# A change to a kernel

A Trainium2 kernel in Tile for eight cores. Each change is traced through the code before it is run; then its result is given, and at the end why.

## The inputs

From the reference program:

~~~python
kernel_name = 'mk_seq_postln_d1_jaxref_r8_d3b959'
~~~

The reference program's inputs, by name, type and shape, before any split over the cores:

~~~text
L0_attn_x: bfloat16 [16, 512, 128]
L0_attn_wq: bfloat16 [128, 1024]
L0_attn_wk_down: bfloat16 [128, 64]
L0_attn_wv_down: bfloat16 [128, 64]
L0_attn_wk_up: bfloat16 [32, 128]
L0_attn_wv_up: bfloat16 [32, 128]
L0_attn_wo: bfloat16 [1024, 128]
L0_ffn_w1_w: bfloat16 [512, 128]
L0_ffn_w1_s: bfloat16 [512]
L0_ffn_w2_w: bfloat16 [512, 128]
L0_ffn_w2_s: bfloat16 [512]
L0_ffn_h1_w: bfloat16 [512, 512]
L0_ffn_h1_s: bfloat16 [512]
L0_ffn_h2_w: bfloat16 [512, 512]
L0_ffn_h2_s: bfloat16 [512]
L0_ffn_w3_w: bfloat16 [128, 512]
L0_ffn_w3_s: bfloat16 [128]
~~~

## The kernel

This version passes the check below.

~~~python
import concourse.bass as bass
import concourse.tile as tile
from concourse import mybir
from concourse.libnrt import (
    PhysicalAddress,
    get_dma_mask_from_physical,
    logical_to_physical_core_id,
)
from concourse.masks import make_identity
BF = mybir.dt.bfloat16
F32 = mybir.dt.float32
ACT = mybir.ActivationFunctionType
ALU = mybir.AluOpType
ET = mybir.EngineType
X = mybir.AxisListType.X
def input_shard_spec():
    return {"L0_attn_x": (("core_a", "core_b", "hbm"), None, None)}
def kernel(tc, ins, outs):
    nc = tc.nc
    out = outs[0]
    x = ins["L0_attn_x"]
    B, T, D, H, G, L = 2, 512, 128, 8, 2, 32
    SC = 128 ** -0.5
    from contextlib import ExitStack
    with ExitStack() as es:
        cp = es.enter_context(tc.tile_pool(name="const", bufs=1))
        wk = es.enter_context(tc.tile_pool(name="work", bufs=2))
        big = es.enter_context(tc.tile_pool(name="big", bufs=2, space=bass.MemoryType.PSUM))
        sm = es.enter_context(tc.tile_pool(name="sm", bufs=4, space=bass.MemoryType.PSUM))
        def ct(shape, dt, name):
            return cp.tile(shape, dt, name=name)
        x_nat = [ct([128, 4, 128], BF, f"xn{b}") for b in range(B)]
        wq = [ct([128, 512], BF, f"wq{g}") for g in range(G)]
        wku = ct([32, 128], BF, "wku")
        wvu = ct([32, 128], BF, "wvu")
        wkd = ct([128, 64], BF, "wkd")
        wvd = ct([128, 64], BF, "wvd")
        wo = ct([128, 8, 128], BF, "wo")
        w1 = ct([128, 4, 128], BF, "w1")
        w2 = ct([128, 4, 128], BF, "w2")
        h1 = ct([128, 4, 512], BF, "h1")
        h2 = ct([128, 4, 512], BF, "h2")
        w3 = ct([128, 512], BF, "w3")
        sc_bf = ct([128, 17], BF, "scbf")
        sy, sa = nc.sync, nc.scalar
        sy.dma_start(out=x_nat[0][:], in_=x[0].rearrange("(p t) d -> p t d", t=4))
        sa.dma_start(out=wkd[:], in_=ins["L0_attn_wk_down"][:, :])
        sy.dma_start(out=wq[0][:], in_=ins["L0_attn_wq"][:, 0:512])
        sa.dma_start(out=wku[:], in_=ins["L0_attn_wk_up"][:, :])
        sy.dma_start(out=wvd[:], in_=ins["L0_attn_wv_down"][:, :])
        sy.dma_start(out=wq[1][:], in_=ins["L0_attn_wq"][:, 512:1024])
        sy.dma_start(out=x_nat[1][:], in_=x[1].rearrange("(p t) d -> p t d", t=4))
        sy.dma_start(out=wvu[:], in_=ins["L0_attn_wv_up"][:, :])
        sy.dma_start(out=w1[:], in_=ins["L0_ffn_w1_w"].rearrange("(p t) i -> p t i", t=4))
        sy.dma_start(out=w2[:], in_=ins["L0_ffn_w2_w"].rearrange("(p t) i -> p t i", t=4))
        sy.dma_start(out=h1[:], in_=ins["L0_ffn_h1_w"].rearrange("(p t) i -> p t i", t=4))
        for k, nm in enumerate(["w1_s", "w2_s", "h1_s", "h2_s"]):
            sy.dma_start(out=sc_bf[:, 4 * k:4 * k + 4], in_=ins["L0_ffn_" + nm].rearrange("(p t) -> p t", t=4))
        sy.dma_start(out=sc_bf[:, 16:17], in_=ins["L0_ffn_w3_s"].rearrange("(p t) -> p t", t=1))
        sy.dma_start(out=wo[:], in_=ins["L0_attn_wo"].rearrange("(h e) m -> e h m", h=8))
        sy.dma_start(out=h2[:], in_=ins["L0_ffn_h2_w"].rearrange("(p t) i -> p t i", t=4))
        sy.dma_start(out=w3[:], in_=ins["L0_ffn_w3_w"][:, :])
        warm = ct([128, 512], BF, "warm")
        nc.vector.memset(warm[:], 0.0)
        ident = ct([128, 128], BF, "ident")
        make_identity(nc, ident[:])
        wps = sm.tile([128, 512], F32, name="wps", tag="sm")
        def keep_warm(n, w=128):
            for _ in range(n):
                nc.tensor.matmul(wps[:, 0:w], lhsT=warm[:, 0:128], rhs=warm[:, 0:w], start=True, stop=True)
        V = ct([128, B, 4, G, 33], BF, "V")
        nc.gpsimd.memset(V[:, :, :, :, 32:33], 1.0)
        nhalf = ct([128, 4], F32, "nhalf")
        nc.gpsimd.memset(nhalf[:], -0.5)
        s_f = ct([128, 17], F32, "sf")
        def evac(eng, dst, src):
            if eng == "a":
                nc.scalar.copy(dst, src)
            else:
                nc.vector.tensor_copy(dst, src)
        def transpose4(dst, srcs, np_=128, eng="v"):
            ps = sm.tile([128, 4, 128], BF, name="tp", tag="sm")
            for k, s in enumerate(srcs):
                nc.tensor.transpose(ps[:, k, 0:np_], s, ident[0:np_, 0:np_])
            evac(eng, dst, ps[:, 0:len(srcs), 0:np_])
        xT = [ct([128, 512], BF, f"xT{b}") for b in range(B)]
        def do_xT(b, engs="vv"):
            xv = xT[b][:].rearrange("d (p t) -> d t p", t=4)
            pss = [sm.tile([128, 2, 128], BF, name="tpx", tag="sm") for _ in range(2)]
            for t in range(4):
                nc.tensor.transpose(pss[t // 2][:, t % 2, :], x_nat[b][:, t, :], ident[:])
            for hf in range(2):
                evac(engs[hf], xv[:, 2 * hf:2 * hf + 2, :], pss[hf][:])
        wkdT = ct([32, G, 128], BF, "wkdT")
        Wk = ct([128, G, 128], BF, "Wk")
        def do_wkdT():
            ps = sm.tile([32, G, 128], BF, name="pswk", tag="sm")
            for g in range(G):
                nc.tensor.transpose(ps[:, g, :], wkd[:, 32 * g:32 * g + 32], ident[:])
            nc.vector.tensor_copy(wkdT[:], ps[:])
        def do_Wk(eng="v"):
            ps = sm.tile([128, G, 128], F32, name="psW", tag="sm")
            for g in range(G):
                nc.tensor.matmul(ps[:, g, :], lhsT=wkdT[:, g, :], rhs=wku[:], start=True, stop=True)
            evac(eng, Wk[:], ps[:])
        qT = [[ct([128, 4, 512], BF, "qT00")]]
        kT = [[ct([128, 512], BF, "kT00")]]
        def do_k(b, g, eng="v"):
            ps = sm.tile([128, 512], F32, name="psk", tag="sm")
            nc.tensor.matmul(ps[:], lhsT=Wk[:, g, :], rhs=xT[b][:], start=True, stop=True)
            evac(eng, kT[b][g][:], ps[:])
        def do_q(b, g, h, eng="v"):
            ps = sm.tile([128, 512], F32, name="psq", tag="sm")
            nc.tensor.matmul(ps[:], lhsT=wq[g][:, 128 * h:128 * h + 128], rhs=xT[b][:], start=True, stop=True)
            evac(eng, qT[b][g][:, h, :], ps[:])
        wqT = ct([128, 8, 128], BF, "wqT")
        wkuT = ct([128, 1, 32], BF, "wkuT")
        A = [ct([128, 128], BF, f"A{g}") for g in range(G)]
        wkr = ct([128, G, 4, 32], BF, "wkr")
        qa = {(b, g): ct([128, 512], BF, f"qa{b}{g}") for b, g in [(0, 1), (1, 0), (1, 1)]}
        kr = {k: ct([128, 512], BF, f"kr{k[0]}{k[1]}") for k in qa}
        def do_wqT(g, eng="v"):
            transpose4(wqT[:, 4 * g:4 * g + 4, :], [wq[g][:, 128 * k:128 * k + 128] for k in range(4)], eng=eng)
        def do_A(g, eng="v"):
            ps = sm.tile([128, 128], F32, name="psA", tag="sm")
            for h in range(4):
                nc.tensor.matmul(ps[:, 32 * h:32 * h + 32], lhsT=wqT[:, 4 * g + h, :], rhs=wkuT[:, 0, :], start=True, stop=True)
            evac(eng, A[g][:], ps[:])
        def do_kr(b, g, eng="v"):
            ps = sm.tile([128, 512], F32, name="psk", tag="sm")
            nc.tensor.matmul(ps[:], lhsT=wkr[:, g, :, :].rearrange("d c l -> d (c l)"), rhs=xT[b][:], start=True, stop=True)
            evac(eng, kr[b, g][:], ps[:])
        def do_qa(b, g, eng="v"):
            ps = sm.tile([128, 512], F32, name="psq", tag="sm")
            nc.tensor.matmul(ps[:], lhsT=A[g][:], rhs=xT[b][:], start=True, stop=True)
            evac(eng, qa[b, g][:], ps[:])
        def do_v(b):
            ps = sm.tile([128, 4, G, 32], F32, name="psv", tag="sm")
            for j in range(4):
                nc.tensor.matmul(ps[:, j, :, :].rearrange("p g l -> p (g l)"), lhsT=xT[b][:, 128 * j:128 * j + 128], rhs=wvd[:], start=True, stop=True)
            nc.vector.tensor_copy(V[:, b, :, :, 0:32], ps[:])
        ynT = [[ct([128, 512], BF, f"ynT{b}{g}") for g in range(G)] for b in range(B)]
        halves = [(b, g, hp) for b in range(B) for g in range(G) for hp in range(2)]
        WID = [512, 384, 384]
        P = {}
        def score(k, jj):
            b, g, hp = halves[k]
            if hp == 0:
                P[b, g, jj] = wk.tile([128, 4, WID[jj]], BF, name=f"P{jj}")
            pt = P[b, g, jj]
            ps = big.tile([128, 2, 512], F32, name="ps", tag="big")
            for j, o in ([(jj, 0)] if jj < 2 else [(2, 0), (3, 256)]):
                for c in range(2):
                    h = 2 * hp + c
                    if (b, g) == (0, 0):
                        lhsT, rhs = kT[b][g][:, 128 * j:128 * j + 128], qT[b][g][:, h, 128 * j:512]
                    else:
                        rows = slice(32 * h, 32 * h + 32)
                        lhsT, rhs = kr[b, g][rows, 128 * j:128 * j + 128], qa[b, g][rows, 128 * j:512]
                    nc.tensor.matmul(ps[:, c, o:o + 512 - 128 * j], lhsT=lhsT, rhs=rhs, start=True, stop=True)
            nc.scalar.activation(pt[:, 2 * hp:2 * hp + 2, :], ps[:, :, 0:WID[jj]], ACT.Exp, scale=SC)
            if jj < 2:
                v = pt[:, 2 * hp:2 * hp + 2, 0:128]
                pat = [[0, 2], [1, 128]]
                nc.gpsimd.affine_select(out=v, in_=v, pattern=pat, compare_op=ALU.is_ge, fill=0.0, base=0, channel_multiplier=-1)
            else:
                for o in (0, 256):
                    v = pt[:, 2 * hp:2 * hp + 2, o:o + 128]
                    nc.gpsimd.affine_select(out=v, in_=v, pattern=[[0, 2], [1, 128]], compare_op=ALU.is_ge, fill=0.0, base=0, channel_multiplier=-1)
        YN = {}
        YP = {}
        ND = {(k, r): 2 if k < 4 else 4 for k in range(7) for r in ((0, 1, 2), (3,))}
        def pv_mm(k, rows):
            b, g, hp = halves[k]
            if k not in YP:
                yb = sm.tile([128, 512], F32, name="yp", tag="sm")
                YP[k] = yb[:, 0:264].rearrange("p (i c l) -> p i c l", i=4, c=2), yb
            yp, yb = YP[k]
            for _ in range(ND.get((k, rows), 0)):
                nc.tensor.matmul(yb[:, 384:512], lhsT=warm[:, 0:128], rhs=warm[:, 0:128], start=True, stop=True)
            for i in rows:
                for c in range(2):
                    for j in range(i + 1):
                        jj = min(j, 2)
                        o = 128 * (i - j) + (256 if j == 3 else 0)
                        nc.tensor.matmul(yp[:, i, c, :], lhsT=P[b, g, jj][:, 2 * hp + c, o:o + 128],
                                         rhs=V[:, b, j, g, :], start=(j == 0), stop=(j == i))
        def pv_norm(k):
            b, g, hp = halves[k]
            if hp == 0:
                YN[b, g] = wk.tile([128, 4, 4, 32], BF, name="yn")
            yp = YP[k][0]
            rs = wk.tile([128, 4, 2, 1], F32, name="rs")
            nc.vector.reciprocal(rs[:], yp[:, :, :, 32:33])
            nc.vector.tensor_tensor(YN[b, g][:, :, 2 * hp:2 * hp + 2, :], yp[:, :, :, 0:32], rs[:].broadcast_to([128, 4, 2, 32]), ALU.mult)
        def pva(k):
            pv_mm(k, (0, 1, 2))
        def pvb(k):
            pv_mm(k, (3,))
            pv_norm(k)
        def pv(k):
            pva(k)
            pvb(k)
        def yT(b, g):
            tp = sm.tile([128, 4, 128], BF, name="tpy", tag="sm")
            for i in range(4):
                nc.tensor.transpose(tp[:, i, :], YN[b, g][:, i, :, :].rearrange("p h l -> p (h l)"), ident[:])
            nc.vector.tensor_copy(ynT[b][g][:], tp[:].rearrange("p i q -> p (i q)"))
        Bm = ct([128, G, 128], BF, "Bm")
        wvuT = ct([128, 1, 32], BF, "wvuT")
        def do_Bm0():
            transpose4(wvuT[:], [wvu[:]], 32)
        def do_Bm1():
            ps = sm.tile([128, G, 128], F32, name="psB", tag="sm")
            for g in range(G):
                for h in range(4):
                    nc.tensor.matmul(ps[32 * h:32 * h + 32, g, :], lhsT=wvuT[:, 0, :], rhs=wo[:, 4 * g + h, :], start=True, stop=True)
            nc.vector.tensor_copy(Bm[:], ps[:])
        def ln_stats(ps, n, how):
            st = wk.tile([128, 4, 6], F32, name="st")
            mv = wk.tile([128, 4, 2], F32, name="mv")
            rstd = wk.tile([128, 4], F32, name="rstd")
            ve = wk.tile([128, 4], F32, name="ve")
            for t in range(n):
                nc.vector.bn_stats(st[:, t, :], ps[:, t, :])
            for t in range(n):
                nc.vector.bn_aggr(mv[:, t, :], st[:, t, :])
            nc.vector.tensor_scalar(ve[:, 0:n], mv[:, 0:n, 1], 1e-5, None, ALU.add)
            if how == "pool":
                nc.gpsimd.tensor_tensor(rstd[:, 0:n], ve[:, 0:n], nhalf[:, 0:n], ALU.pow)
            else:
                nc.scalar.activation(rstd[:, 0:n], ve[:, 0:n], ACT.Sqrt)
                nc.vector.reciprocal(rstd[:, 0:n], rstd[:, 0:n])
            return ps, n, mv, rstd
        def ln_apply(dst, st):
            ps, n, mv, rstd = st
            for t in range(n):
                nc.vector.tensor_scalar(dst[:, t, :], ps[:, t, :], mv[:, t, 0:1], rstd[:, t:t + 1], ALU.subtract, ALU.mult)
        LN = {}
        z = [ct([128, 4, 128], BF, f"z{b}") for b in range(B)]
        zT = [ct([128, 4, 128], BF, f"zT{b}") for b in range(B)]
        PSO = {}
        def wo_mm(b, ts):
            if b not in PSO:
                PSO[b] = sm.tile([128, 4, 128], F32, name="pso", tag="sm")
            for t in ts:
                nc.tensor.matmul(PSO[b][:, t, :], lhsT=xT[b][:].rearrange("c (p t) -> c t p", t=4)[:, t, :], rhs=ident[:], start=True, stop=False)
                for g in range(G):
                    nc.tensor.matmul(PSO[b][:, t, :], lhsT=ynT[b][g][:].rearrange("c (p t) -> c t p", t=4)[:, t, :], rhs=Bm[:, g, :],
                                     start=False, stop=(g == 1))
        def wo_ln(b):
            LN[b] = ln_stats(PSO[b], 4, "pool")
        def do_zT(b, eng="v"):
            transpose4(zT[b][:], [z[b][:, t, :] for t in range(4)], eng=eng)
        w1T = ct([128, 4, 128], BF, "w1T")
        w2T = ct([128, 4, 128], BF, "w2T")
        h1T = ct([128, 4, 4, 128], BF, "h1T")
        h2T = ct([128, 4, 4, 128], BF, "h2T")
        w3T = ct([128, 4, 128], BF, "w3T")
        w3s = ct([128, 512], BF, "w3s")
        def do_scales():
            nc.gpsimd.tensor_copy(s_f[:], sc_bf[:])
            nc.gpsimd.tensor_scalar(w3s[:], w3[:], s_f[:, 16:17], None, ALU.mult)
        def do_w12(i, eng="v"):
            d, s = [(w1T, w1), (w2T, w2)][i]
            transpose4(d[:], [s[:, t, :] for t in range(4)], eng=eng)
        def do_h(hT, hn, ob, eng="v"):
            v = hn[:, ob, :].rearrange("o (p t) -> o t p", t=4)
            transpose4(hT[:, :, ob, :], [v[:, t, :] for t in range(4)], eng=eng)
        def do_w3(eng="v"):
            v = w3s[:].rearrange("o (p t) -> o t p", t=4)
            transpose4(w3T[:], [v[:, t, :] for t in range(4)], eng=eng)
        hA = [ct([128, 4, 512], BF, f"hA{b}") for b in range(B)]
        hB = [ct([128, 4, 512], BF, f"hB{b}") for b in range(B)]
        hC = [ct([128, 4, 512], BF, f"hC{b}") for b in range(B)]
        L0 = {}
        def ffn0_mm(b, t, pool):
            zz = zT[b][:].rearrange("d t p -> d (t p)")
            if pool is big:
                ps = big.tile([128, 2, 512], F32, name="pab", tag="big")
                pa, pb = ps[:, 0, :], ps[:, 1, :]
            else:
                pa = sm.tile([128, 512], F32, name="pa", tag="sm")[:]
                pb = sm.tile([128, 512], F32, name="pb", tag="sm")[:]
            nc.tensor.matmul(pa, lhsT=w1T[:, t, :], rhs=zz, start=True, stop=True)
            nc.tensor.matmul(pb, lhsT=w2T[:, t, :], rhs=zz, start=True, stop=True)
            g1 = wk.tile([128, 512], BF, name="g1")
            nc.scalar.activation(g1[:], pa, ACT.Silu, scale=s_f[:, t:t + 1])
            L0[b, t] = pb, g1
        def ffn0_gate(b, t):
            pb, g1 = L0[b, t]
            nc.vector.scalar_tensor_tensor(hA[b][:, t, :], pb, s_f[:, 4 + t:5 + t], g1[:], ALU.mult, ALU.mult)
        HP = {}
        def ffn_mm(b, src, hT, op):
            ps = HP[b, op] = big.tile([128, 2, 512], F32, name="psh", tag="big")
            for c in range(2):
                for t in range(4):
                    nc.tensor.matmul(ps[:, c, :], lhsT=hT[:, t, 2 * op + c, :], rhs=src[:, t, :], start=(t == 0), stop=(t == 3))
        def ffn_act(b, dst, so, op):
            for c in range(2):
                ob = 2 * op + c
                nc.scalar.activation(dst[:, ob, :], HP[b, op][:, c, :], ACT.Gelu, scale=s_f[:, so + ob:so + ob + 1])
        def ffn_s(b, src, dst, hT, so, c0, c1, obs):
            for ob in obs:
                ps = sm.tile([128, c1 - c0], F32, name="pss", tag="sm")
                for t in range(4):
                    nc.tensor.matmul(ps[:], lhsT=hT[:, t, ob, :], rhs=src[:, t, c0:c1], start=(t == 0), stop=(t == 3))
                nc.scalar.activation(dst[:, ob, c0:c1], ps[:], ACT.Gelu, scale=s_f[:, so + ob:so + ob + 1])
        def ffn_h(b, src, dst, hT, so, c0=0, c1=512, ops=(0, 1)):
            for op in ops:
                ps = big.tile([128, 2, 512], F32, name="psh", tag="big")
                for c in range(2):
                    ob = 2 * op + c
                    for t in range(4):
                        nc.tensor.matmul(ps[:, c, 0:c1 - c0], lhsT=hT[:, t, ob, :], rhs=src[:, t, c0:c1], start=(t == 0), stop=(t == 3))
                for c in range(2):
                    ob = 2 * op + c
                    nc.scalar.activation(dst[:, ob, c0:c1], ps[:, c, 0:c1 - c0], ACT.Gelu, scale=s_f[:, so + ob:so + ob + 1])
        ob_ = [ct([128, 4, 128], BF, f"o{b}") for b in range(B)]
        PS3 = {}
        def ffn3(b, t0, t1):
            ps = PS3[b, t0] = sm.tile([128, t1 - t0, 128], F32, name="ps3", tag="sm")
            for t in range(t0, t1):
                nc.tensor.matmul(ps[:, t - t0, :], lhsT=zT[b][:, t, :], rhs=ident[:], start=True, stop=False)
                for kb in range(4):
                    nc.tensor.matmul(ps[:, t - t0, :], lhsT=hC[b][:, kb, 128 * t:128 * t + 128], rhs=w3T[:, kb, :], start=False, stop=(kb == 3))
        def ln3(b, t0, t1, how):
            LN[b, t0] = ln_stats(PS3[b, t0], t1 - t0, how)
        recv = ct([128, B, 8, 512], BF, "recv")
        ov = out.rearrange("(r b) (p t) d -> b p r (t d)", b=B, t=4)
        chunks = [(0, 0, 512), (1, 0, 256), (1, 256, 512)]
        def gather(cc, cs):
            for arm in tc.SwitchCoreId([ET.Pool, ET.SP]):
                rank = arm.logical % 8
                base = arm.logical - rank
                par = arm.node_id_4 & 1
                if rank == 0:
                    n = 0
                    for r in range(1, 8):
                        n += bin(get_dma_mask_from_physical(
                            logical_to_physical_core_id(base + r, par, trn_type="TRN2"), arm.pa.phys)).count("1")
                    if cs[0] == 0:
                        cc.wait_entry_barrier(synchronizes=[recv[:]])
                    for c in cs:
                        b, f0, f1 = chunks[c]
                        nc.sync.dma_start(out=ov[b, :, 0, f0:f1], in_=ob_[b][:].rearrange("p t d -> p (t d)")[:, f0:f1])
                        cc.wait_inc(cc.sems[c], n, acquire=[recv[:, b, :, f0:f1]])
                        nc.sync.dma_start(out=ov[b, :, 1:8, f0:f1], in_=recv[:, b, 1:8, f0:f1])
                else:
                    tgt = PhysicalAddress.from_phys(logical_to_physical_core_id(base, par, trn_type="TRN2"))
                    mask = get_dma_mask_from_physical(arm.pa.phys, tgt.phys)
                    for c in cs:
                        b, f0, f1 = chunks[c]
                        cc.remote_dma(recv[:, b, rank, f0:f1], ob_[b][:].rearrange("p t d -> p (t d)")[:, f0:f1], remote_sem=cc.sems[c],
                                      pid=tgt.pnc, routing_id=tgt.rid, dma_engine_mask=mask)
        with tc.collective(replica_groups=[list(range(8))], shared_outs=[recv[:]], sems=len(chunks)) as cc, \
                tc.manual_schedule(engines={ET.PE, ET.Activation, ET.DVE, ET.Pool}):
            keep_warm(4, 512)
            do_xT(0, "av")
            do_wkdT()
            keep_warm(2)
            do_q(0, 0, 0, "v")
            do_Wk("a")
            do_q(0, 0, 1, "v")
            do_k(0, 0, "a")
            keep_warm(4)
            nc.gpsimd.tensor_copy(wkr[:], wkd[:].rearrange("d (g o l) -> d g o l", g=2, o=1).broadcast_to([128, 2, 4, 32]))
            F = {
                0: lambda: (do_q(0, 0, 2), do_q(0, 0, 3, "a")),
                1: lambda: (transpose4(wkuT[:], [wku[:]], 32), do_wqT(1)),
                2: lambda: (do_A(1), do_kr(0, 1)),
                3: lambda: (do_v(0), do_qa(0, 1)),
                4: lambda: pva(0),
                5: lambda: pvb(0),
                6: lambda: (do_xT(1), do_wqT(0)),
                7: lambda: pva(1),
                8: lambda: (pvb(1), do_A(0)),
                9: lambda: (do_kr(1, 0), yT(0, 0)),
                10: lambda: (do_qa(1, 0), do_v(1)),
                11: lambda: (pva(2), do_scales()),
                12: lambda: (pvb(2), do_w12(0), do_Bm0()),
                13: lambda: pva(3),
                14: lambda: pvb(3),
                15: lambda: (do_kr(1, 1), do_qa(1, 1)),
                16: lambda: (yT(0, 1), do_Bm1()),
                17: lambda: wo_mm(0, (0, 1)),
                18: lambda: (wo_mm(0, (2, 3)), wo_ln(0)),
                19: lambda: do_w12(1),
                20: lambda: pva(4),
                21: lambda: (pvb(4), ln_apply(z[0], LN[0])),
                22: lambda: pva(5),
                23: lambda: (pvb(5), do_zT(0)),
            }
            for k in range(8):
                for jj in range(3):
                    score(k, jj)
                    F[3 * k + jj]()
            ffn0_mm(0, 0, big)
            pv_mm(6, (0, 1, 2))
            pv_mm(6, (3,))
            ffn0_mm(0, 1, big)
            pv_mm(7, (0, 1, 2, 3))
            ffn0_gate(0, 0)
            pv_norm(6)
            ffn0_gate(0, 1)
            do_h(h1T, h1, 0, "a")
            ffn0_mm(0, 2, big)
            yT(1, 0)
            pv_norm(7)
            ffn0_mm(0, 3, big)
            do_h(h1T, h1, 1, "a")
            ffn0_gate(0, 2)
            yT(1, 1)
            do_h(h1T, h1, 2, "a")
            ffn0_gate(0, 3)
            wo_mm(1, (0, 1, 2, 3))
            do_h(h1T, h1, 3)
            wo_ln(1)
            ffn_mm(0, hA[0], h1T, 0)
            ffn_act(0, hB[0], 8, 0)
            do_h(h2T, h2, 0)
            do_h(h2T, h2, 1)
            ln_apply(z[1], LN[1])
            ffn_mm(0, hA[0], h1T, 1)
            ffn_act(0, hB[0], 8, 1)
            do_h(h2T, h2, 2)
            do_h(h2T, h2, 3)
            do_zT(1)
            do_w3("a")
            ffn0_mm(1, 0, sm)
            ffn0_mm(1, 1, sm)
            ffn0_gate(1, 0)
            ffn0_gate(1, 1)
            ffn_mm(0, hB[0], h2T, 0)
            ffn0_mm(1, 2, sm)
            ffn0_mm(1, 3, sm)
            ffn0_gate(1, 2)
            ffn0_gate(1, 3)
            ffn_mm(0, hB[0], h2T, 1)
            ffn_act(0, hC[0], 12, 0)
            ffn_act(0, hC[0], 12, 1)
            ffn_s(1, hA[1], hB[1], h1T, 8, 0, 256, (0, 1, 2, 3))
            ffn3(0, 0, 4)
            ln3(0, 0, 4, "pool")
            ffn_s(1, hA[1], hB[1], h1T, 8, 256, 512, (0, 1, 2, 3))
            ln_apply(ob_[0], LN[0, 0])
            gather(cc, [0])
            ffn_s(1, hB[1], hC[1], h2T, 12, 0, 256, (0, 1, 2, 3))
            ffn_s(1, hB[1], hC[1], h2T, 12, 256, 512, (0, 1))
            ffn3(1, 0, 2)
            ln3(1, 0, 2, "pool")
            ffn_s(1, hB[1], hC[1], h2T, 12, 256, 512, (2, 3))
            ln_apply(ob_[1][:, 0:2, :], LN[1, 0])
            ffn3(1, 2, 4)
            ln3(1, 2, 4, "act")
            ln_apply(ob_[1][:, 2:4, :], LN[1, 2])
            gather(cc, [1, 2])
~~~

## The check

Each version is built for the chip and then run in the instruction-level simulator with its race detector on. The run must end, and the outputs must be finite and agree with the reference within bounds. A version can fail by a data race, a semaphore race, a deadlock, NaN or inf, wrong values, a read of memory that it has not written, or a refusal by the build. The simulator fills memory that was never written with NaN and refuses most reads of bytes that still belong to an earlier tile. Tile gives a tile its slot at its first write; tiles of one tag take their slots in the order in which the code first writes them, while other ready work may be reordered; a deadlock over slots is found when the kernel is built.

## Change 1, to the kernel above

~~~diff
--- before.py
+++ after.py
@@ -30,7 +30,8 @@
         def ct(shape, dt, name):
             return cp.tile(shape, dt, name=name)
         x_nat = [ct([128, 4, 128], BF, f"xn{b}") for b in range(B)]
-        wq = [ct([128, 512], BF, f"wq{g}") for g in range(G)]
+        wq_all = ct([128, 1024], BF, "wq")
+        wq = [wq_all[:, 0:512], wq_all[:, 512:1024]]
         wku = ct([32, 128], BF, "wku")
         wvu = ct([32, 128], BF, "wvu")
         wkd = ct([128, 64], BF, "wkd")
@@ -45,10 +46,10 @@
         sy, sa = nc.sync, nc.scalar
         sy.dma_start(out=x_nat[0][:], in_=x[0].rearrange("(p t) d -> p t d", t=4))
         sa.dma_start(out=wkd[:], in_=ins["L0_attn_wk_down"][:, :])
-        sy.dma_start(out=wq[0][:], in_=ins["L0_attn_wq"][:, 0:512])
+        sy.dma_start(out=wq[0], in_=ins["L0_attn_wq"][:, 0:512])
         sa.dma_start(out=wku[:], in_=ins["L0_attn_wk_up"][:, :])
         sy.dma_start(out=wvd[:], in_=ins["L0_attn_wv_down"][:, :])
-        sy.dma_start(out=wq[1][:], in_=ins["L0_attn_wq"][:, 512:1024])
+        sy.dma_start(out=wq[1], in_=ins["L0_attn_wq"][:, 512:1024])
         sy.dma_start(out=x_nat[1][:], in_=x[1].rearrange("(p t) d -> p t d", t=4))
         sy.dma_start(out=wvu[:], in_=ins["L0_attn_wv_up"][:, :])
         sy.dma_start(out=w1[:], in_=ins["L0_ffn_w1_w"].rearrange("(p t) i -> p t i", t=4))
@@ -83,9 +84,10 @@
             for k, s in enumerate(srcs):
                 nc.tensor.transpose(ps[:, k, 0:np_], s, ident[0:np_, 0:np_])
             evac(eng, dst, ps[:, 0:len(srcs), 0:np_])
-        xT = [ct([128, 512], BF, f"xT{b}") for b in range(B)]
+        xT_all = ct([128, B, 512], BF, "xT")
+        xT = [xT_all[:, b, :] for b in range(B)]
         def do_xT(b, engs="vv"):
-            xv = xT[b][:].rearrange("d (p t) -> d t p", t=4)
+            xv = xT[b].rearrange("d (p t) -> d t p", t=4)
             pss = [sm.tile([128, 2, 128], BF, name="tpx", tag="sm") for _ in range(2)]
             for t in range(4):
                 nc.tensor.transpose(pss[t // 2][:, t % 2, :], x_nat[b][:, t, :], ident[:])
@@ -107,11 +109,11 @@
         kT = [[ct([128, 512], BF, "kT00")]]
         def do_k(b, g, eng="v"):
             ps = sm.tile([128, 512], F32, name="psk", tag="sm")
-            nc.tensor.matmul(ps[:], lhsT=Wk[:, g, :], rhs=xT[b][:], start=True, stop=True)
+            nc.tensor.matmul(ps[:], lhsT=Wk[:, g, :], rhs=xT[b], start=True, stop=True)
             evac(eng, kT[b][g][:], ps[:])
         def do_q(b, g, h, eng="v"):
             ps = sm.tile([128, 512], F32, name="psq", tag="sm")
-            nc.tensor.matmul(ps[:], lhsT=wq[g][:, 128 * h:128 * h + 128], rhs=xT[b][:], start=True, stop=True)
+            nc.tensor.matmul(ps[:], lhsT=wq[g][:, 128 * h:128 * h + 128], rhs=xT[b], start=True, stop=True)
             evac(eng, qT[b][g][:, h, :], ps[:])
         wqT = ct([128, 8, 128], BF, "wqT")
         wkuT = ct([128, 1, 32], BF, "wkuT")
@@ -128,11 +130,11 @@
             evac(eng, A[g][:], ps[:])
         def do_kr(b, g, eng="v"):
             ps = sm.tile([128, 512], F32, name="psk", tag="sm")
-            nc.tensor.matmul(ps[:], lhsT=wkr[:, g, :, :].rearrange("d c l -> d (c l)"), rhs=xT[b][:], start=True, stop=True)
+            nc.tensor.matmul(ps[:], lhsT=wkr[:, g, :, :].rearrange("d c l -> d (c l)"), rhs=xT[b], start=True, stop=True)
             evac(eng, kr[b, g][:], ps[:])
         def do_qa(b, g, eng="v"):
             ps = sm.tile([128, 512], F32, name="psq", tag="sm")
-            nc.tensor.matmul(ps[:], lhsT=A[g][:], rhs=xT[b][:], start=True, stop=True)
+            nc.tensor.matmul(ps[:], lhsT=A[g][:], rhs=xT[b], start=True, stop=True)
             evac(eng, qa[b, g][:], ps[:])
         def do_v(b):
             ps = sm.tile([128, 4, G, 32], F32, name="psv", tag="sm")
@@ -169,6 +171,7 @@
                     nc.gpsimd.affine_select(out=v, in_=v, pattern=[[0, 2], [1, 128]], compare_op=ALU.is_ge, fill=0.0, base=0, channel_multiplier=-1)
         YN = {}
         YP = {}
+        RS = ct([128, 64], F32, "RS")
         ND = {(k, r): 2 if k < 4 else 4 for k in range(7) for r in ((0, 1, 2), (3,))}
         def pv_mm(k, rows):
             b, g, hp = halves[k]
@@ -190,9 +193,9 @@
             if hp == 0:
                 YN[b, g] = wk.tile([128, 4, 4, 32], BF, name="yn")
             yp = YP[k][0]
-            rs = wk.tile([128, 4, 2, 1], F32, name="rs")
-            nc.vector.reciprocal(rs[:], yp[:, :, :, 32:33])
-            nc.vector.tensor_tensor(YN[b, g][:, :, 2 * hp:2 * hp + 2, :], yp[:, :, :, 0:32], rs[:].broadcast_to([128, 4, 2, 32]), ALU.mult)
+            rs = RS[:, 8 * k:8 * k + 8].rearrange("p (i c o) -> p i c o", i=4, o=1)
+            nc.vector.reciprocal(rs, yp[:, :, :, 32:33])
+            nc.vector.tensor_tensor(YN[b, g][:, :, 2 * hp:2 * hp + 2, :], yp[:, :, :, 0:32], rs.broadcast_to([128, 4, 2, 32]), ALU.mult)
         def pva(k):
             pv_mm(k, (0, 1, 2))
         def pvb(k):
@@ -216,11 +219,12 @@
                 for h in range(4):
                     nc.tensor.matmul(ps[32 * h:32 * h + 32, g, :], lhsT=wvuT[:, 0, :], rhs=wo[:, 4 * g + h, :], start=True, stop=True)
             nc.vector.tensor_copy(Bm[:], ps[:])
-        def ln_stats(ps, n, how):
+        def ln_stats(ps, n, how, into=None):
             st = wk.tile([128, 4, 6], F32, name="st")
-            mv = wk.tile([128, 4, 2], F32, name="mv")
-            rstd = wk.tile([128, 4], F32, name="rstd")
             ve = wk.tile([128, 4], F32, name="ve")
+            if into is None:
+                into = wk.tile([128, 4, 2], F32, name="mv"), wk.tile([128, 4], F32, name="rstd")
+            mv, rstd = into
             for t in range(n):
                 nc.vector.bn_stats(st[:, t, :], ps[:, t, :])
             for t in range(n):
@@ -240,16 +244,16 @@
         z = [ct([128, 4, 128], BF, f"z{b}") for b in range(B)]
         zT = [ct([128, 4, 128], BF, f"zT{b}") for b in range(B)]
         PSO = {}
-        def wo_mm(b, ts):
-            if b not in PSO:
+        def wo_mm(b, ts, fresh=False):
+            if b not in PSO or fresh:
                 PSO[b] = sm.tile([128, 4, 128], F32, name="pso", tag="sm")
             for t in ts:
-                nc.tensor.matmul(PSO[b][:, t, :], lhsT=xT[b][:].rearrange("c (p t) -> c t p", t=4)[:, t, :], rhs=ident[:], start=True, stop=False)
+                nc.tensor.matmul(PSO[b][:, t, :], lhsT=xT[b].rearrange("c (p t) -> c t p", t=4)[:, t, :], rhs=ident[:], start=True, stop=False)
                 for g in range(G):
                     nc.tensor.matmul(PSO[b][:, t, :], lhsT=ynT[b][g][:].rearrange("c (p t) -> c t p", t=4)[:, t, :], rhs=Bm[:, g, :],
                                      start=False, stop=(g == 1))
-        def wo_ln(b):
-            LN[b] = ln_stats(PSO[b], 4, "pool")
+        def wo_ln(b, into=None):
+            LN[b] = ln_stats(PSO[b], 4, "pool", into)
         def do_zT(b, eng="v"):
             transpose4(zT[b][:], [z[b][:, t, :] for t in range(4)], eng=eng)
         w1T = ct([128, 4, 128], BF, "w1T")
@@ -316,6 +320,70 @@
                 for c in range(2):
                     ob = 2 * op + c
                     nc.scalar.activation(dst[:, ob, c0:c1], ps[:, c, 0:c1 - c0], ACT.Gelu, scale=s_f[:, so + ob:so + ob + 1])
+        onec = ct([128, 1], BF, "onec")
+        nc.gpsimd.memset(onec[:], 1.0)
+        okt = ct([128, 64], BF, "okt")
+        nokt = ct([1, 1], F32, "nokt")
+        bad = ct([1, 1], mybir.dt.int32, "bad")
+        kS = ct([128, 512], BF, "kS")
+        yS = ct([128, 4, B * 256], BF, "yS")
+        def guard_elem():
+            t1 = wk.tile([128, 64], F32, name="t1")
+            nc.vector.tensor_scalar(t1[:], RS[:], 1e25, None, ALU.is_le)
+            nc.vector.scalar_tensor_tensor(okt[:], RS[:], 1e-30, t1[:], ALU.is_ge, ALU.mult)
+        def guard_count():
+            ps = sm.tile([1, 64], F32, name="psg", tag="sm")
+            nc.tensor.matmul(ps[:], lhsT=onec[:], rhs=okt[:], start=True, stop=True)
+            nc.vector.reduce_sum(nokt[:], ps[:], axis=X)
+            nc.vector.tensor_scalar(bad[:], nokt[:], 8191.5, None, ALU.is_lt)
+        def slow_attention():
+            with tc.For_i(0, B) as b, tc.For_i(0, G) as g:
+                xb = xT_all[:, bass.ds(b, 1), :].rearrange("d o q -> d (o q)")
+                ps = sm.tile([128, 512], F32, name="psk", tag="sm")
+                nc.tensor.matmul(ps[:], lhsT=Wk[:, bass.ds(g, 1), :].rearrange("d o e -> d (o e)"), rhs=xb, start=True, stop=True)
+                nc.vector.tensor_copy(kS[:], ps[:])
+                with tc.For_i(0, 4) as h:
+                    ps = sm.tile([128, 512], F32, name="psq", tag="sm")
+                    nc.tensor.matmul(ps[:], lhsT=wq_all[:, bass.ds(g * 512 + h * 128, 128)], rhs=xb, start=True, stop=True)
+                    qS = wk.tile([128, 512], BF, name="qS")
+                    nc.vector.tensor_copy(qS[:], ps[:])
+                    for i in range(4):
+                        w = 128 * i + 128
+                        ps = sm.tile([128, 512], F32, name="ss", tag="sm")
+                        nc.tensor.matmul(ps[:, 0:w], lhsT=qS[:, w - 128:w], rhs=kS[:, 0:w], start=True, stop=True)
+                        s = wk.tile([128, 512], F32, name="sS")
+                        nc.vector.tensor_scalar(s[:, 0:w], ps[:, 0:w], SC, None, ALU.mult)
+                        nc.gpsimd.affine_select(out=s[:, w - 128:w], in_=s[:, w - 128:w], pattern=[[-1, 128]], compare_op=ALU.is_ge,
+                                                fill=-3e38, base=0, channel_multiplier=1)
+                        m = wk.tile([128, 1], F32, name="mS")
+                        nc.vector.reduce_max(m[:], s[:, 0:w], axis=X)
+                        nc.vector.tensor_scalar(s[:, 0:w], s[:, 0:w], m[:, 0:1], None, ALU.subtract)
+                        pr = wk.tile([128, 512], BF, name="pS")
+                        nc.scalar.activation(pr[:, 0:w], s[:, 0:w], ACT.Exp)
+                        pt = wk.tile([128, 4, 128], BF, name="ptS")
+                        transpose4(pt[:, 0:i + 1, :], [pr[:, 128 * j:128 * j + 128] for j in range(i + 1)])
+                        yp = sm.tile([128, 33], F32, name="ypS", tag="sm")
+                        for j in range(i + 1):
+                            nc.tensor.matmul(yp[:], lhsT=pt[:, j, :], rhs=V[:, bass.ds(b, 1), j, bass.ds(g, 1), :].rearrange("p o u l -> p (o u l)"),
+                                             start=(j == 0), stop=(j == i))
+                        r = wk.tile([128, 1], F32, name="rS")
+                        nc.vector.reciprocal(r[:], yp[:, 32:33])
+                        nc.vector.tensor_scalar(yS[:, i, bass.ds(b * 256 + g * 128 + h * 32, 32)], yp[:, 0:32], r[:, 0:1], None, ALU.mult)
+        def slow_path():
+            slow_attention()
+            for b in range(B):
+                for g in range(G):
+                    transpose4(ynT[b][g][:].rearrange("c (i q) -> c i q", i=4),
+                               [yS[:, i, 256 * b + 128 * g:256 * b + 128 * g + 128] for i in range(4)])
+            wo_mm(0, (0, 1, 2, 3), fresh=True)
+            wo_ln(0)
+            ln_apply(z[0], LN[0])
+            do_zT(0)
+            for t in range(4):
+                ffn0_mm(0, t, sm)
+                ffn0_gate(0, t)
+            wo_mm(1, (0, 1, 2, 3))
+            wo_ln(1, LN[1][2:])
         ob_ = [ct([128, 4, 128], BF, f"o{b}") for b in range(B)]
         PS3 = {}
         def ffn3(b, t0, t1):
@@ -407,6 +475,7 @@
             ffn0_mm(0, 2, big)
             yT(1, 0)
             pv_norm(7)
+            guard_elem()
             ffn0_mm(0, 3, big)
             do_h(h1T, h1, 1, "a")
             ffn0_gate(0, 2)
@@ -414,8 +483,12 @@
             do_h(h1T, h1, 2, "a")
             ffn0_gate(0, 3)
             wo_mm(1, (0, 1, 2, 3))
+            guard_count()
             do_h(h1T, h1, 3)
             wo_ln(1)
+            flag = nc.values_load(bad[0:1, 0:1], engines=[ET.PE, ET.Activation, ET.DVE, ET.Pool], min_val=0, max_val=1)
+            with tc.If(flag > 0, preferred_fallthrough_block=False):
+                slow_path()
             ffn_mm(0, hA[0], h1T, 0)
             ffn_act(0, hB[0], 8, 0)
             do_h(h2T, h2, 0)
~~~

### Trace

1. The hunks in order.
 - `wq` becomes two views of one [128,1024] tile, and the two DMA destinations lose `[:]`.
 - `xT` becomes two views of `xT_all` [128,2,512]; the uses in `do_xT`, `do_k`, `do_q`, `do_kr`, `do_qa` and `wo_mm` change to match.
 - `RS` [128,64] F32 replaces the rotating `rs`.
 - `ln_stats`, `wo_mm` and `wo_ln` gain `into` and `fresh`.
 - New constants are `onec`, `okt`, `nokt`, `bad`, `kS` and `yS`, with new `work` tags `t1`, `qS`, `sS`, `mS`, `pS`, `ptS` and `rS`.
 - New functions are `guard_elem`, `guard_count`, `slow_attention` and `slow_path`.
 - The schedule gains the two guard calls, `values_load` and `tc.If`.

2. Is a view used where a tile is still expected? `do_v` reads `xT[b][:, 128*j:128*j+128]` and `do_wqT` reads `wq[g][:, 128*k:...]`; both slice a 2-D view. `do_xT` and `wo_mm` call `.rearrange` directly on the view. `wq[1]` is columns 512:1024, which its own DMA fills. Every use resolves to the same bytes as before.

3. Does merging `xT` add an ordering cycle? `do_xT(1)` writes `xT_all[:,1,:]` at F[6], after the batch-0 readers of F[0] to F[3]; `wo_mm(0)` reads batch 0 at F[17]. Even whole-tile tracking would only make later instructions wait on earlier ones in written order. No backward edge arises.

4. `RS` columns: k=0 writes 0:8, k=3 writes 24:32, k=7 writes 56:64. The rearrange with i=4, o=1 gives [128,4,2,1], the shape of `yp[:, :, :, 32:33]`. The broadcast to [128,4,2,32] matches `yp[:, :, :, 0:32]`. `guard_elem` follows `pv_norm(7)`, and `pv_norm(6)` ran earlier, so all 64 columns are written before they are read. Both sides are VectorE; the Trainium skill warns that program order alone does not make a VectorE read-after-write safe, but these are tracked tile accesses, for which Tile emits the wait.

5. Guard arithmetic. `t1` is 1 where RS ≤ 1e25; `okt` is (RS ≥ 1e-30)·t1, so 0 or 1, exact in bf16. The matmul with `onec` [128,1] yields [1,64] in fp32, each 128 in the good case. The sum is 8192; `8192 < 8191.5` is false, so `bad`=0. One failing element gives 8191 and `bad`=1. The value lies within `min_val=0, max_val=1`. `onec` is memset on Pool before its use. The count has an fp32 output, so nothing accumulates in low precision.

6. PSUM slots. `big` takes 2 × 2 banks and `sm` 4 × 1, eight in all, unchanged. Around `guard_count`, `PSO[1]` holds one `sm` slot until `ln_apply(z[1])`. `psg` needs one, and is freed by the `reduce_sum` that stands before the evacuation of `do_h(h1T, h1, 3)` on VectorE. The matmul into `psg` waits for `okt`, issued on VectorE before `ffn0_gate(0, 2)`; that chain needs nothing later on TensorE. YP[6] and YP[7] are already normalised. Three slots suffice for `psg` and the transposes.

7. Slots inside the slow path, with `PSO[1]` held and three free. `psk` is copied to `kS`, then freed; `psq` goes to `qS`; `ss` goes to `sS`; `tp` is evacuated; `ypS` is read by the reciprocal and scaling. Each ends before the next two are needed. Later, fresh `PSO[0]` plus `PSO[1]` is two; it ends at `ln_apply(z[0])`, before `do_zT`. `ffn0_mm(0,t,sm)` takes pa and pb, two of three; its gate follows at once. No slot cycle.

8. Does the conditional leave LN[1] on different tiles in the two paths? `wo_ln(1)` before the `If` allocates mv and rstd. Inside, `LN[1][2:]` is `(mv, rstd)`, and `wo_mm(1)` without `fresh` reuses the `PSO[1]` tile. `ln_apply(z[1], LN[1])` after the join therefore reads the same three buffers whichever way the branch goes. For mv (bufs=2), the slow LN[0] pair takes the slot freed by the earlier `ln_apply(z[0])`. `zT[0]` and `hA[0]` are constants rewritten in place. This closes.

9. Slow-path legality. `affine_select` on Pool works on `s` in SBUF, so PSUM is not touched by GpSimd. Transposes write BF PSUM, 4×128×2 = 1 KiB. `yS` column is b·256+g·128+h·32: first 0, middle (1,0,2) 320, last 480; 480+32 = 512 = B·256. `wq_all` start is at most 512+384 = 896, plus 128 = 1024. The i loop has w = 128, 256, 384, 512, and `pr` is read only for j ≤ i, the columns written. Mask keeps row − column ≥ 0, which is causal. `ynT` from `yS` has (i q) order, as `yT` has.

10. Are four engines enough for the flag? The slow path issues on TensorE, ScalarE, VectorE and GpSimd; it has no `nc.sync` or DMA call. `values_load` names exactly those four. `bad` is written on VectorE before the load. How `If` and nested `For_i` treat the idle SP queue is not shown; the loop barriers matter only when the branch is taken, which needs a denominator above 1e30 or below 1e-25. SP's later `gather` work waits on `ob_[0]` through Tile.

11. Space: `yS` adds 4 KiB, `kS` 1 KiB and the work tags about 10 KiB; existing constants are dominated by 24 KiB of hA/hB/hC, 16 KiB of `recv` and weights, far under 208 KiB.

12. Nothing traced fails. The riskiest new access is the rewrite of `PSO[1]`, mv and rstd inside the `If` while the join reads them; `wo_ln(1, LN[1][2:])` closes it by keeping the same tiles. Residual doubt rests on builder handling of a conditional with nested loops under a manual schedule. The forecast is a pass, with the branch expected not to be taken.

Verdict before the run: it passes the check (chance of passing: 75 in 100).

### Result

The version deadlocked.

~~~text
concourse.bass_interp.DeadlockException: Deadlock detected!
Tile psk_905 (needed by I-881, BassTileLoopBlock from kernel.py::340) is waiting for a slot of tag 'sm' of pool 'sm' (bufs=4); only 1 of that tag's slots is held (by pso_830), but this control-flow block can't start until as many are free as its body uses.
If the tiles on a line above must be live at the same time, raise bufs= for their tag or give some of them another tag.
Core 0 deadlocked waiting for tile slot psk_905 (space=PSUM, bytes=262144, tag=Some("sm_sm_104")) in instruction I-881
Core 0, ins I-1021, InstMatmult from kernel.py::85 deadlocked waiting for instruction I-944, InstTensorScalarPtr from kernel.py::371 to complete in instruction I-1021
Core 0, ins I-1021, InstMatmult from kernel.py::85 deadlocked waiting for instruction I-906, InstMatmult from kernel.py::343 to start in instruction I-1021
Core 0, ins I-1021, InstMatmult from kernel.py::85 deadlocked waiting for instruction I-1013, InstMatmult from kernel.py::367 to start in instruction I-1021
Core 0, ins I-1021, InstMatmult from kernel.py::85 deadlocked waiting for instruction I-881, BassTileLoopBlock from kernel.py::340 to start in instruction I-1021
Core 0, ins I-1022, InstMatmult from kernel.py::85 deadlocked waiting for instruction I-967, InstTensorScalarPtr from kernel.py::371 to complete in instruction I-1022
Core 0, ins I-1022, InstMatmult from kernel.py::85 deadlocked waiting for instruction I-906, InstMatmult from kernel.py::343 to start in instruction I-1022
Core 0, ins I-1022, InstMatmult from kernel.py::85 deadlocked waiting for instruction I-1013, InstMatmult from kernel.py::367 to start in instruction I-1022
Core 0, ins I-1022, InstMatmult from kernel.py::85 deadlocked waiting for instruction I-1021, InstMatmult from kernel.py::85 to start in instruction I-1022
Core 0, ins I-1023, InstMatmult from
~~~

## Trying a fix

The message, cut at its end, says the loop block at line 340 needs slots of tag 'sm' (bufs=4) and `pso_830` holds one. Counting from that line, line 343 is the `psk` matmul and 371 the scaling into `yS`, so the block is `slow_attention`; its body likely uses all four slots. `wo_mm(1, ...)` writes `PSO[1]` before the `If`; `slow_path` rewrites it, and `ln_apply(z[1], LN[1])` reads it after the join, so it cannot be released. Step 7 counted live tiles, not the block's reservation. `wo_ln(1, LN[1][2:])` and the unfresh `wo_mm(1, ...)` set this up. With the loop body as written, `PSO[1]` may not live across the branch. Normalising into `z[1]` first and recomputing with fresh tiles inside supplies that, and also frees `mv` and `rstd`; more bufs would exceed eight banks.

~~~diff
--- before.py
+++ after.py
@@ -383,6 +383,7 @@
                 ffn0_mm(0, t, sm)
                 ffn0_gate(0, t)
-            wo_mm(1, (0, 1, 2, 3))
-            wo_ln(1, LN[1][2:])
+            wo_mm(1, (0, 1, 2, 3), fresh=True)
+            wo_ln(1)
+            ln_apply(z[1], LN[1])
         ob_ = [ct([128, 4, 128], BF, f"o{b}") for b in range(B)]
         PS3 = {}
@@ -487,4 +488,5 @@
             do_h(h1T, h1, 3)
             wo_ln(1)
+            ln_apply(z[1], LN[1])
             flag = nc.values_load(bad[0:1, 0:1], engines=[ET.PE, ET.Activation, ET.DVE, ET.Pool], min_val=0, max_val=1)
             with tc.If(flag > 0, preferred_fallthrough_block=False):
@@ -494,5 +496,4 @@
             do_h(h2T, h2, 0)
             do_h(h2T, h2, 1)
-            ln_apply(z[1], LN[1])
             ffn_mm(0, hA[0], h1T, 1)
             ffn_act(0, hB[0], 8, 1)
~~~

Before the branch, `z[1]` takes the last reads of `PSO[1]`, `mv` and `rstd`, so all four `sm` slots can be free for the loop. Inside, fresh tiles end at their own `ln_apply`, and only constant tiles cross the join. No PSUM or SBUF is added. The remaining risk is a nested-loop reservation or a builder fault in the dynamic slices that the slot deadlock hid; a pass is more likely than not. Chance of passing: 74 in 100.

The patched version was refused by the build.

~~~text
ValueError: tc.If if_I-884: instruction I-10100 in arm block tile_context_88_test_kernel_if_I-884_true executes on engine SP, but the condition value is only available on Activation, DVE, PE, Pool — engines without the condition value skip the If's arms entirely, so this work would never execute and anything synchronizing with it would deadlock at the join. Make the condition value available on SP (e.g. values_load(..., engines=...) or alloc_registers(..., engines=...) that include it), or move this work out of the If.
~~~

### A second try, on top of the first

The run shows that the first fault is gone: no slot deadlock is reported, and a fault that it hid now shows. The build refuses `tc.If` `if_I-884` because instruction I-10100 in its true arm runs on SP, while the flag exists only on Activation, DVE, PE and Pool. `slow_path` issues no DMA, but the full barrier at a loop's back edge takes in all five engines, so the `For_i` loops over `B`, `G` and 4 heads likely put I-10100 there. Step 10 counted compute engines only and left SP open. The line at fault is the `engines=` list of `values_load`. SP must hold the same flag to enter or skip the arm with the others; adding `ET.SP` does that, while moving the loops out would lose the guard.

~~~diff
--- before.py
+++ after.py
@@ -489,5 +489,5 @@
             wo_ln(1)
             ln_apply(z[1], LN[1])
-            flag = nc.values_load(bad[0:1, 0:1], engines=[ET.PE, ET.Activation, ET.DVE, ET.Pool], min_val=0, max_val=1)
+            flag = nc.values_load(bad[0:1, 0:1], engines=[ET.PE, ET.Activation, ET.DVE, ET.Pool, ET.SP], min_val=0, max_val=1)
             with tc.If(flag > 0, preferred_fallthrough_block=False):
                 slow_path()
~~~

With SP in the list, all five engines hold the condition value, so no instruction in the arm lacks it. SP reads `bad` after VectorE writes it, and its weight loads and the `gather` stand on either side of the branch. The new risk is that SP lies outside the `manual_schedule` engines, so its load or an input DMA may be placed badly against the branch; a later fault may also remain hidden. A pass is still likelier. Chance of passing: 77 in 100.

The patched version passed the check.

The run confirms that both refusals are gone once `ET.SP` is in the list, not that I-10100 was loop-barrier work; the patched version was not run on a chip. The two patches together cure both faults and keep the guard: the first frees the slot, the second gives SP the flag. They give up the placement of `ln_apply(z[1], LN[1])` behind the branch, recompute `z[1]` when the branch is taken, and tie SP to the flag. Likely untaken, the branch leaves `slow_path` values untested.

## Why change 1 failed

The message supplies the deciding rule: a control-flow block whose body uses no tile that already holds a slot of a tag cannot start until as many slots of that tag are free as its body uses. With three of four free at entry and the block refused, the body uses all four. Before the change no `tc.If` or `tc.For_i` enclosed `sm` tiles, so a slot released by one tile could serve the next while `PSO[1]` stayed live.

The second message supplies another rule: an engine without the condition value skips the arms entirely, so each engine with an instruction in an arm needs that value, whether or not the author wrote work for it there. `values_load` with `ET.SP` provides it.

On a chip. The build stops while the instructions are being ordered, so no program exists and nothing reaches a chip.

The trace in hindsight. Step 7 went wrong. It listed the slow path's tiles by lifetime and closed with "No slot cycle". It counted the tiles live at the same time, as in straight-line code; the loop block must instead find as many slots free as its body uses before it starts. The body makes 14 `sm` tile calls on a tag with four slots, while `PSO[1]` stays held. That count raises the question which the step did not ask; the exact start rule comes from the message.

Step 8 noted that `PSO[1]` is read after the join, yet treated this as a matter of values; it is also what keeps the slot held. Step 6's count for `psg` before the branch is sound.

Step 10 also went wrong. It took the engines from the written calls and set the loop barriers aside as mattering "only when the branch is taken". The build checks the arm's instructions in any case, and it found one on SP. Step 12's doubt about nested loops in a conditional was near both faults but was not followed. The patched version passes with no `sm` tile live across the branch and the flag loaded on SP as well.

To carry over. When a change puts tile allocations inside a Tile loop or branch, count the slots of each tag that the whole body uses, which is at most `bufs` however many tile calls it makes, and compare them with those free at entry, subtracting every tile of that tag that is written before the block and still used after it but not inside it. Frees inside the body did not lower that demand enough in this case. For a branch, also list every engine that has an instruction in an arm, including ones that the written calls do not name, and make the condition value available on each.
